# A change to a kernel

A Trainium2 kernel in raw Bass. Each change is traced through the code before it is run; then its result is given, and at the end why.

## The inputs

From the reference program:

~~~python
kernel_name = 'mk_hybrid_d1_jaxref_r8_8c02e3'
~~~

The reference program's inputs, by name, type and shape:

~~~text
L0_attn_a_x: float32 [8, 512, 128]
L0_attn_a_W_qkv: float32 [128, 384]
L0_attn_a_W_out: float32 [128, 128]
L0_attn_b_w_qkv: float32 [384, 128]
L0_attn_b_w_ky: float32 [128, 128]
L0_attn_b_w_proj: float32 [128, 128]
L0_ffn_sg_w: float32 [256, 128]
L0_ffn_su_w: float32 [256, 128]
L0_ffn_sd_w: float32 [128, 256]
L0_ffn_router_w: float32 [8, 128]
L0_ffn_routing_bias: float32 [8]
L0_ffn_wg: float32 [8, 256, 128]
L0_ffn_wu: float32 [8, 256, 128]
L0_ffn_wd: float32 [8, 128, 256]
~~~

## The kernel

This version passes the check below. Parts that the changes do not touch are left out, as marked.

~~~python
from contextlib import ExitStack
import numpy as np
import concourse.bass as bass
from concourse import mybir
F32 = mybir.dt.float32
F32R = mybir.dt.float32r
ALU = mybir.AluOpType
ACT = mybir.ActivationFunctionType
AX = mybir.AxisListType
B, T, D = 8, 512, 128
H, HD = 16, 8
TT = T // 128
E, INNER = 9, 256
IC = INNER // 128
ROUTED = E - 1
SCALE = HD ** -0.5
LN_EPS = 1e-5
EPS = 1e-6
CLIP_LO, CLIP_HI = float(np.exp(np.float32(-15.0))), float(np.exp(np.float32(15.0)))
ROPE_BASE = 500000.0
GROUPS = H // 4
PARTS = 4
HALF = H // 2
OW = HALF * HD + HALF
OT = 2 * OW
def shape_constants():
# ... lines 27 to 30 left out
    cos = np.tile(np.cos(emb), (1, H)).astype(np.float32)
    sin = np.tile(np.sin(emb) * sign, (1, H)).astype(np.float32)
# ... lines 33 to 42 left out
    tables["minus_low"] = np.tile(np.repeat(-rows, HD, axis=0), (4, 1))
    tables["choice_rank"] = np.tile(np.arange(ROUTED, 0, -1, dtype=np.float32), (128, TT))
    return {k: np.ascontiguousarray(v, dtype=np.float32).reshape(v.shape[0], -1) for k, v in tables.items()}
CONSTANTS = {"rope_q": 2 * T, "rope_k": 2 * TT * D, "identity": 128, "same_head": D, "head_mask": H,
             "minus_low": 2,
             "choice_rank": TT * ROUTED}
WEIGHTS = {"w_qk_rot": 2 * D, "w_qkv": 3 * D, "w_out": D, "b_q": GROUPS * 128, "b_ky": GROUPS * 128,
# ... lines 50 to 52 left out
def build(nc, x_in, ins, out):
    ctx = ExitStack()
    with ctx:
        def sb(name, shape, dtype=F32):
            return ctx.enter_context(nc.sbuf_tensor(name, shape, dtype))
        def sem(name):
            return ctx.enter_context(nc.semaphore(name))
        psum = ctx.enter_context(nc.psum_tensor("psum", [128, 8, 512], F32))
        def bank(n, width=512):
            return psum[:, n, 0:width]
        x_res = sb("x_res", [128, (B + 1) * TT * D])
        const = {k: sb(k, [128, w]) for k, w in CONSTANTS.items() if not k.startswith("rope")}
# ... lines 65 to 72 left out
        xT = sb("xT", [128, T])
        def xs(n, t=0, tiles=1):
            return x_res[:, bass.ds((n - 1) * (TT * D) + t * D, tiles * D)]
        starts = {engine: [] for engine in ("tensor", "vector", "scalar", "pool")}
        def signals(engine, prefix, passed=1.0, **steps):
            made = [(sem(f"{prefix}_{name}"), k) for name, k in steps.items()]
            starts[engine] += [(s, int(k * passed)) for s, k in made]
            return [s for s, _ in made]
        def start(eng, engine):
            for s, k in starts[engine]:
                eng.sem_inc(s, k)
        stacks = sb("stacks", [128, (H + 2 + GROUPS) * T], F32R)
        ring_a = sb("ring_a", [128, 8 * T])
        ring_b = sb("ring_b", [128, 8 * T])
        r_rows = sb("r_rows", [128, 2, GROUPS * T])
        values = sb("values", [128, TT, H, OW])
# ... lines 89 to 93 left out
        logit = sb("logit", [128, TT, ROUTED])
        route = sb("route", [128, 6, TT, ROUTED])
        best = sb("best", [128, 6, TT])
        gate_weight = sb("gate_weight", [128, TT, ROUTED])
        dram_r = nc.dram_tensor("r_scratch", (H, 128), F32, kind="Internal").ap()
        loaded_x0, loaded_x, loaded_first, loaded = (sem(k) for k in ("loaded_x0", "loaded_x", "loaded_first", "loaded"))
        setup = sem("setup")
        SETUP = 5 + 2 * TT
        first_loads = ["identity", "w_qkv", "w_qk_rot", "rope_q", "rope_k", "same_head", "w_out", "head_mask"]
        rest_loads = [k for k in [*const, *w] if k not in first_loads]
        class Norm:
            def __init__(self, name, used, used_count, used_before=0):
                self.used, self.used_count, self.used_before = used, used_count, used_before
                self.stats_done, self.mean_done, self.var_ready, self.hat_ready = signals(
                    "vector", name, stats_done=TT, mean_done=TT, var_ready=1, hat_ready=TT)
                self.rstd_ready, = signals("pool", name, rstd_ready=1)
                self.turned, = signals("tensor", name, turned=1)
                self.xT_ready, = signals("scalar", name, xT_ready=1)
                self.go = sem(f"{name}_go")
            def vector_stats(self, v, n):
                for t in range(TT):
                    nc.vector.bn_stats(stats[:, t, :], xs(n, t)).then_inc(self.stats_done, 1)
                v.wait_ge(self.stats_done, n * TT + TT)
                v.wait_ge(self.hat_ready, n * TT)
                v.sem_inc(self.go, 1)
                for t in range(TT):
                    nc.vector.bn_aggr(mean_var[:, t, :], stats[:, t, :]).then_inc(self.mean_done, 1)
                v.wait_ge(self.mean_done, n * TT + TT)
                nc.vector.tensor_scalar(var_eps[:], mean_var[:, :, 1], LN_EPS, None, ALU.add).then_inc(self.var_ready, 1)
            def pool_rstd(self, p, n):
                p.wait_ge(self.var_ready, n + 1)
                nc.gpsimd.tensor_tensor(rstd[:], var_eps[:], neg_half[:], ALU.pow).then_inc(self.rstd_ready, 1)
            def vector_hat(self, v, n):
                v.wait_ge(self.rstd_ready, n + 1)
                v.wait_ge(self.turned, n)
                for t in range(TT):
                    nc.vector.tensor_scalar(x_hat[:, t, :], xs(n, t), mean_var[:, t, 0:1], rstd[:, t:t + 1],
                                            ALU.subtract, ALU.mult).then_inc(self.hat_ready, 1)
            def tensor_turn(self, pe, n, to):
                pe.wait_ge(self.hat_ready, n * TT + TT)
                pe.wait_ge(self.xT_ready, n)
                for t in range(TT):
                    mm = nc.tensor.transpose(bank(to)[:, t * 128:(t + 1) * 128], x_hat[:, t, :], ident[:])
                mm.then_inc(self.turned, 1)
            def scalar_copy(self, a, n, frm):
                a.wait_ge(self.turned, n + 1)
                a.wait_ge(self.used, n * self.used_count - self.used_before)
                nc.scalar.copy(xT[:], bank(frm)).then_inc(self.xT_ready, 1)
        def num_den(first_bank):
            return psum[:, first_bank:first_bank + 2, :].rearrange("p b (t n) -> p (b t) n", t=2)
        def after(eng, previous):
            if previous:
                x_done, count, norm = previous
                eng.wait_ge(x_done, count)
                eng.wait_ge(norm.xT_ready, B + 2)
# ... lines 149 to 239 left out
        def attn_a_scalar(a):
            na.scalar_copy(a, 1, 6)
            with a.Fori(1, B + 1) as b:
                a.wait_ge(a_prod, 4 * b + 4)
                a.wait_ge(a_sum, b)
                nc.scalar.copy(v_ones[:, :, 0:D], psum[:, 2:2 + TT, D:2 * D]).then_inc(a_v, 1)
                for n, e in enumerate((q_exp, k_exp)):
                    a.wait_ge(a_min, 2 * b + n + 1)
                    nc.scalar.activation(e, e, ACT.Exp).then_inc(a_exp, 1)
                na.scalar_copy(a, b + 1, 6)
                a.wait_ge(a_oT, b + 1)
                a.wait_ge(a_y, b)
                nc.scalar.copy(oT[:], bank(7)).then_inc(a_oTc, 1)
        def attn_a_pool(p):
            na.pool_rstd(p, 1)
            with p.Fori(1, B + 1) as b:
                na.pool_rstd(p, b + 1)
        silu_out = ring_a[:, 0:IC * T].rearrange("p (c n) -> p c n", c=IC)
        hidden = ring_a[:, IC * T:3 * IC * T].rearrange("p (e c n) -> p e c n", e=2, c=IC)
        w_gate = w["w_gate"][:].rearrange("p (e c n) -> p e c n", e=E, c=IC)
        w_up = w["w_up"][:].rearrange("p (e c n) -> p e c n", e=E, c=IC)
        w_down = w["w_down"][:].rearrange("p (e c n) -> p e c n", e=E, c=IC)
        by_expert = lambda ap: ap.rearrange("p (t e) -> p t e", e=ROUTED)
        spread = lambda ap: ap.unsqueeze(2).broadcast_to([128, TT, ROUTED])
        EC = E * IC
        XC = 1 + ROUTED * TT
        LINKS = 17
        class Experts:
            def __init__(self, name, previous):
                self.previous = previous
                self.logits, self.gate_up, self.y = signals("tensor", name, logits=1, gate_up=EC, y=E)
                self.logit_ready, self.chain, self.weight_ready, self.hidden, self.x = signals(
                    "vector", name, logit_ready=1, chain=LINKS, weight_ready=1, hidden=EC, x=XC)
                self.exp_ready, self.silu = signals("scalar", name, exp_ready=1, silu=EC)
                self.norm = Norm(name, self.gate_up, EC)
                self.done = (self.x, (B + 1) * XC, self.norm)
            def tensor(self, pe):
                after(pe, self.previous)
                self.norm.tensor_turn(pe, 1, 6)
                with pe.Fori(1, B + 1) as b:
                    pe.wait_ge(self.norm.xT_ready, b + 1)
                    pe.wait_ge(self.logit_ready, b)
                    for t in range(TT):
                        mm = nc.tensor.matmul(psum[:, 7, t * ROUTED:(t + 1) * ROUTED], xT[:, t * 128:(t + 1) * 128],
                                              w["w_router"][:], start=True, stop=True)
                    mm.then_inc(self.logits, 1)
                    for e in range(E + 1):
                        if e < E:
                            for c in range(IC):
                                pe.wait_ge(self.hidden, b * EC + max(e * IC + c - 1, 0))
                                nc.tensor.matmul(bank(c), w_gate[:, e, c, :], xT[:], start=True, stop=True)
                                nc.tensor.matmul(bank(2 + c), w_up[:, e, c, :], xT[:], start=True,
                                                 stop=True).then_inc(self.gate_up, 1)
                        if e == E - 1:
                            self.norm.tensor_turn(pe, b + 1, 6)
                        if e > 0:
                            pe.wait_ge(self.hidden, b * EC + e * IC)
                            done = 0 if e < 3 else 1 + (e - 3) * TT
                            pe.wait_ge(self.x, b * XC + done)
                            for t in range(TT):
                                for c in range(IC):
                                    mm = nc.tensor.matmul(tiles(bank(4 + (e - 1) % 2))[:, t, :],
                                                          hidden[:, (e - 1) % 2, c, t * 128:(t + 1) * 128],
                                                          w_down[:, e - 1, c, :], start=c == 0, stop=c == IC - 1)
                            mm.then_inc(self.y, 1)
            def scalar(self, a):
                after(a, self.previous)
                self.norm.scalar_copy(a, 1, 6)
                with a.Fori(1, B + 1) as b:
                    a.wait_ge(self.logit_ready, b + 1)
                    nc.scalar.activation(route[:, 0], logit[:], ACT.Exp, scale=-1.0).then_inc(self.exp_ready, 1)
                    for e in range(E):
                        for c in range(IC):
                            a.wait_ge(self.gate_up, b * EC + e * IC + c + 1)
                            a.wait_ge(self.hidden, b * EC + max(e * IC + c - 1, 0))
                            nc.scalar.activation(silu_out[:, c, :], bank(c), ACT.Silu).then_inc(self.silu, 1)
                    self.norm.scalar_copy(a, b + 1, 6)
            def pool(self, p):
                after(p, self.previous)
                self.norm.pool_rstd(p, 1)
                with p.Fori(1, B + 1) as b:
                    self.norm.pool_rstd(p, b + 1)
            def routing(self, v, b):
                links = [0]
                def link(ins):
                    links[0] += 1
                    ins.then_inc(self.chain, 1)
                    v.wait_ge(self.chain, b * LINKS + links[0])
                v.wait_ge(self.logits, b + 1)
                v.wait_ge(self.exp_ready, b)
                nc.vector.tensor_tensor(logit[:], by_expert(bank(7, TT * ROUTED)), by_expert(w["router_bias"][:]),
                                        ALU.add).then_inc(self.logit_ready, 1)
                v.wait_ge(self.exp_ready, b + 1)
                prob, first, second, score = (route[:, k] for k in range(1, 5))
                left = route[:, 5]
                link(nc.vector.tensor_scalar(score, route[:, 0], 1.0, None, ALU.add))
                link(nc.vector.reciprocal(prob, score))
                link(nc.vector.tensor_reduce(best[:, 0], prob, AX.X, ALU.max))
                rank = by_expert(const["choice_rank"][:])
                for n, (p, chosen) in enumerate(((prob, first), (left, second))):
                    link(nc.vector.tensor_tensor(score, p, spread(best[:, 3 * n]), ALU.is_equal))
                    link(nc.vector.tensor_tensor(score, score, rank, ALU.mult))
                    link(nc.vector.tensor_reduce(best[:, 3 * n + 1], score, AX.X, ALU.max))
                    link(nc.vector.tensor_tensor(chosen, score, spread(best[:, 3 * n + 1]), ALU.is_equal))
                    if n == 0:
                        link(nc.vector.scalar_tensor_tensor(left, first, -2.0, prob, ALU.mult, ALU.add))
                        link(nc.vector.tensor_reduce(best[:, 3], left, AX.X, ALU.max))
                link(nc.vector.tensor_tensor(best[:, 2], best[:, 0], best[:, 3], ALU.add))
                link(nc.vector.reciprocal(best[:, 5], best[:, 2]))
                link(nc.vector.tensor_tensor(score, first, second, ALU.add))
                link(nc.vector.tensor_tensor(score, score, prob, ALU.mult))
                assert links[0] == LINKS, links
                nc.vector.tensor_tensor(gate_weight[:], score, spread(best[:, 5]), ALU.mult).then_inc(self.weight_ready, 1)
            def vector(self, v):
                after(v, self.previous)
                self.norm.vector_stats(v, 1)
                self.norm.vector_hat(v, 1)
                with v.Fori(1, B + 1) as b:
                    self.routing(v, b)
                    for e in range(E + 1):
                        if e < E:
                            for c in range(IC):
                                v.wait_ge(self.silu, b * EC + e * IC + c + 1)
                                if c == 0:
                                    v.wait_ge(self.y, b * E + max(e - 1, 0))
                                nc.vector.tensor_tensor(hidden[:, e % 2, c, :], bank(2 + c), silu_out[:, c, :],
                                                        ALU.mult).then_inc(self.hidden, 1)
                        if e == 4:
                            self.norm.vector_stats(v, b + 1)
                        if e == 6:
                            self.norm.vector_hat(v, b + 1)
                        if e > 0:
                            v.wait_ge(self.y, b * E + e)
                            y = tiles(bank(4 + (e - 1) % 2))
                            if e == 1:
                                nc.vector.tensor_tensor(xs(b, 0, TT), bank(4), xs(b, 0, TT), ALU.add).then_inc(self.x, 1)
                                v.wait_ge(self.weight_ready, b + 1)
                                continue
                            v.wait_ge(self.x, b * XC + 1 + (e - 2) * TT)
                            for t in range(TT):
                                nc.vector.scalar_tensor_tensor(xs(b, t), y[:, t, :], gate_weight[:, t, e - 2:e - 1],
                                                               xs(b, t), ALU.mult, ALU.add).then_inc(self.x, 1)
        UNITS = [(k, k) for k in range(TT)] + [(k, q) for k in range(TT) for q in range(k + 1, TT)]
        NA, NB = 2 * TT, len(UNITS) // 2
        KA, KB = NA * GROUPS, NB * GROUPS
        TICKS = "B0 A0 A1 B1 A2 A3 B2 A4 A5 B3 A6 B4 A7".split()
        NT = len(TICKS)
        assert [t for t in TICKS if t[0] == "A"] == [f"A{i}" for i in range(NA)]
        A_STEPS = [(3, 0), (0, 0), (3, 1), (0, 1), (2, 0), (1, 0), (2, 1), (1, 1)]
        BUILD = {0: 0, 7: 1, 10: 2}
        HALVES = {1: (3, 0), 2: (3, 1), 3: (4, 0), 4: (4, 1), 5: (0, 0), 6: (0, 1), 8: (1, 0), 9: (1, 1), 11: (2, 0), 12: (2, 1)}
        LOGS = {2: 0, 5: 1, 8: 2, 11: 3}
        RING = 4
        head_q = stacks[:, 0:H * T].rearrange("p (h n) -> p h n", h=H)
        stack_ky = stacks[:, H * T:(H + 2) * T].rearrange("p (g n) -> p g n", g=2)
        stack_k = stacks[:, (H + 2) * T:].rearrange("p (g n) -> p g n", g=GROUPS)
        high = sb("high", [128, T], F32R)
        stack_q = sb("stack_q", [128, T], F32R)
        exps = ring_a[:].rearrange("p (r a n) -> p r a n", r=RING, a=2)
        ring = ring_b[:].rearrange("p (r n) -> p r n", r=RING)
        half_sums = sb("half_sums", [OW, 2, T])
        exp_sums, exp_sums_eps, r_tok = (sb(k, [128, TT, 4]) for k in ("exp_sums", "exp_sums_eps", "r_tok"))
        r_rowsT = sb("r_rowsT", [TT * 4, 128])
        class LogAttention:
            def __init__(self, previous):
                self.previous = previous
                (self.v_product, self.b_score, self.sum_b, self.num, self.oT, self.y) = signals(
                    "tensor", "b", v_product=1, b_score=KB, sum_b=KB, num=1, oT=1, y=1)
                self.a_score, = signals("tensor", "b", passed=1 / 2, a_score=KA)
                self.r_turned, = signals("tensor", "b", passed=3 / 4, r_turned=4)
                self.stack_product, = signals("tensor", "b", passed=1 / 4, stack_product=3 * GROUPS)
                (self.v_ready, self.ratio, self.den, self.rec, self.o, self.x) = signals(
                    "vector", "b", v_ready=TT, ratio=KB, den=1, rec=1, o=2, x=1)
                self.clip, self.exp_sum = signals("vector", "b", passed=1 / 2, clip=KA, exp_sum=KA)
                self.sum_eps, self.r_ready = signals("vector", "b", passed=3 / 4, sum_eps=4, r_ready=4)
                self.stack, self.head_q = signals("vector", "b", passed=1 / 4, stack=3 * GROUPS, head_q=H)
                self.abs, self.ln, self.half_ready, self.oTc = signals(
                    "scalar", "b", abs=KB, ln=KB, half_ready=2, oTc=1)
                self.exp, = signals("scalar", "b", passed=1 / 2, exp=KA)
                self.r_copied, = signals("scalar", "b", passed=3 / 4, r_copied=4)
                self.high, = signals("scalar", "b", passed=1 / 4, high=3 * GROUPS)
                self.mask_a, = signals("pool", "b", passed=1 / 2, mask_a=KA)
                self.mask_b, = signals("pool", "b", mask_b=2 * GROUPS)
                self.stored, self.spread = sem("b_stored"), sem("b_spread")
                self.norm = Norm("b", self.stack_product, 3 * GROUPS, 3 * (GROUPS - 1))
                self.go, self.sync_go = sem("b_mask_go"), sem("b_sync_go")
                self.done = (self.x, B + 1, self.norm)
            def spreads(self, b, s):
                return 16 * (4 * (b - 1) + s + 2)
            def build_product(self, pe, b, s, piece):
                if (s, piece) == (0, 0):
                    pe.wait_ge(self.x, b)
                if (s, piece) == (1, 0):
                    pe.wait_ge(self.norm.xT_ready, b + 2)
                pe.wait_ge(self.stack, b * 3 * GROUPS + 3 * s + piece)
                g = (s + 3) % GROUPS
# ... lines 436 to 513 left out
            def tensor(self, pe):
                after(pe, self.previous)
                self.norm.tensor_turn(pe, 1, 7)
                self.tensor_slot(pe, 0, 1, stage_b=False, stage_a=False, chain=False)
                self.tensor_slot(pe, 0, 2, stage_b=False, chain=False)
                self.tensor_slot(pe, 0, 3, stage_b=False)
                with pe.Fori(1, B + 1) as b:
                    pe.wait_ge(self.r_copied, b * 4)
                    pe.wait_ge(self.oTc, b)
                    for t in range(TT):
                        mm = nc.tensor.matmul(tiles(bank(7))[:, t, :], xT[:, t * 128:(t + 1) * 128],
                                              w["b_v"][:], start=True, stop=True)
                    mm.then_inc(self.v_product, 1)
                    for s in range(GROUPS):
                        self.tensor_slot(pe, b, s)
                    for i in (3, 4):
                        for m in range(2):
                            self.weighted_values(pe, b, GROUPS - 1, i, m)
                    pe.wait_ge(self.half_ready, 2 * b + 2)
                    for t in range(TT):
                        for half in range(2):
                            mm = nc.tensor.transpose(num_den(5)[:, t, half * OW:(half + 1) * OW],
                                                     half_sums[:, half, t * 128:(t + 1) * 128], ident[0:OW, 0:OW])
                    mm.then_inc(self.num, 1)
                    pe.wait_ge(self.o, 2 * b + 2)
                    pe.wait_ge(self.r_copied, b * 4 + 4)
                    for t in range(TT):
                        mm = nc.tensor.transpose(tiles(bank(7))[:, t, :], o_tok[:, t, :], ident[:])
                    mm.then_inc(self.oT, 1)
                    pe.wait_ge(self.oTc, b + 1)
                    pe.wait_ge(self.stack, (b + 1) * 3 * GROUPS)
                    for t in range(TT):
                        mm = nc.tensor.matmul(tiles(bank(4))[:, t, :], oT[:, t * 128:(t + 1) * 128], w["b_proj"][:],
                                              start=True, stop=True)
                    mm.then_inc(self.y, 1)
# ... lines 549 to 552 left out
            def scalar_slot(self, a, b, s, stage_b=True, stage_a=True, chain=True):
                for t, tick in enumerate(TICKS):
# ... lines 555 to 562 left out
                    if kind == "B" and stage_b:
# ... lines 564 to 566 left out
                        nc.scalar.activation(ring[:, step % RING, :].rearrange("p (a n) -> p a n", a=2),
                                             psum[:, first:first + 2, :], ACT.Abs, scale=SCALE).then_inc(self.abs, 1)
                    if t in BUILD:
                        a.wait_ge(self.stack_product, b * 3 * GROUPS + 3 * s + BUILD[t] + 1)
                        nc.scalar.copy(high[:], bank(4)).then_inc(self.high, 1)
                    if t == 4 and chain:
                        a.wait_ge(self.r_turned, b * 4 + s + 1)
                        if stage_b:
                            a.wait_ge(self.stored, self.spreads(b, s) - 16)
                        nc.scalar.copy(r_rowsT[:], psum[0:TT * 4, 7, 0:128]).then_inc(self.r_copied, 1)
                    if not stage_b:
                        continue
# ... lines 579 to 590 left out
            def scalar(self, a):
                after(a, self.previous)
                nc.scalar.preload_act_table_set("natural_log_exp_and_others")
                self.norm.scalar_copy(a, 1, 7)
                self.scalar_slot(a, 0, 1, stage_b=False, stage_a=False, chain=False)
                self.scalar_slot(a, 0, 2, stage_b=False, chain=False)
                self.scalar_slot(a, 0, 3, stage_b=False)
                with a.Fori(1, B + 1) as b:
                    for s in range(GROUPS):
                        self.scalar_slot(a, b, s)
                    self.logarithm(a, b, GROUPS - 1, NB - 1)
                    self.copy_half(a, b, 1)
                    a.wait_ge(self.oT, b + 1)
                    a.wait_ge(self.y, b)
                    nc.scalar.copy(oT[:], bank(7)).then_inc(self.oTc, 1)
            def build_stack(self, v, b, s, piece):
                g = (s + 3) % GROUPS
                v.wait_ge(self.high, b * 3 * GROUPS + 3 * s + piece + 1)
                if piece == 1:
                    v.wait_ge(self.a_score, b * KA + s * NA)
                if piece == 2:
                    v.wait_ge(self.b_score, b * KB + s * NB)
                out = (stack_q[:], stack_ky[:, s % 2, :], stack_k[:, g, :])[piece]
                nc.vector.scalar_tensor_tensor(out, high[:].bitcast(F32), const["minus_low"][:, min(piece, 1):min(piece, 1) + 1],
                                               bank(4), ALU.mult, ALU.add).then_inc(self.stack, 1)
                if piece == 0:
                    v.wait_ge(self.stack, b * 3 * GROUPS + 3 * s + 1)
                    v.wait_ge(self.b_score, b * KB + s * NB)
                    for j in range(4):
                        rows = slice(32 * j, 32 * (j + 1))
                        nc.vector.tensor_copy(head_q[rows, 4 * g + j, :], stack_q[rows, :].bitcast(F32)
                                              ).then_inc(self.head_q, 1)
            def sum_exps(self, v, b, s, i):
                qb, pair = A_STEPS[i]
# ... lines 625 to 627 left out
            def vector_slot(self, v, b, s, stage_b=True, stage_a=True, chain=True):
                if chain:
                    self.sum_exps(v, b, s - 1, NA - 1)
                    v.wait_ge(self.exp_sum, b * KA + s * NA)
                    nc.vector.tensor_scalar(exp_sums_eps[:], exp_sums[:], EPS, None, ALU.add).then_inc(self.sum_eps, 1)
                    v.wait_ge(self.sum_eps, b * 4 + s + 1)
                    v.wait_ge(self.r_turned, b * 4 + s)
                    nc.vector.reciprocal(r_tok[:], exp_sums_eps[:]).then_inc(self.r_ready, 1)
                for t, tick in enumerate(TICKS):
                    kind, i = tick[0], int(tick[1])
                    if kind == "A" and stage_a:
                        e = exps[:, i % RING, :, 0:(A_STEPS[i][0] + 1) * 128]
                        v.wait_ge(self.exp, b * KA + s * NA + i + 1)
                        nc.vector.tensor_scalar(e, e, CLIP_HI, CLIP_LO, ALU.min, ALU.max).then_inc(self.clip, 1)
                        if i > 0:
                            self.sum_exps(v, b, s, i - 1)
                    if kind == "B" and stage_b:
                        step = s * NB + i
                        v.wait_ge(self.abs, b * KB + step + 1)
                        if i == 0:
                            v.wait_ge(self.spread, self.spreads(b, s) - 16)
                        for m, (kb, qb) in enumerate(UNITS[2 * i:2 * i + 2]):
                            part = ring[:, step % RING, m * T:(m + 1) * T]
                            ins = nc.vector.scalar_tensor_tensor(part, part, EPS, r_rows[:, s % 2, qb * T:(qb + 1) * T],
                                                                 ALU.add, ALU.mult)
                        ins.then_inc(self.ratio, 1)
                    if t - 1 in BUILD:
                        self.build_stack(v, b, s, BUILD[t - 1])
                    if not stage_b:
                        continue
                    if t == 2 and s == 0:
                        self.norm.vector_stats(v, b + 1)
                    if t == 6 and s == 0:
                        self.norm.vector_hat(v, b + 1)
            def vector(self, v):
                after(v, self.previous)
                self.norm.vector_stats(v, 1)
                self.norm.vector_hat(v, 1)
                self.vector_slot(v, 0, 1, stage_b=False, stage_a=False, chain=False)
                self.vector_slot(v, 0, 2, stage_b=False, chain=False)
                self.vector_slot(v, 0, 3, stage_b=False)
                with v.Fori(1, B + 1) as b:
                    v.wait_ge(self.v_product, b + 1)
                    v.wait_ge(self.sum_b, b * KB)
                    for t in range(TT):
                        for half in range(2):
                            dst = values[:, t, half * HALF:(half + 1) * HALF, :].rearrange("p h n -> p (h n)")
                            dst = diagonal(dst)
                            ins = nc.vector.tensor_copy(dst, psum[:, 7, t * D + half * HALF * HD:
                                                                  t * D + (half + 1) * HALF * HD]
                                                        .rearrange("p (h d) -> p h d", d=HD))
                        ins.then_inc(self.v_ready, 1)
                    for s in range(GROUPS):
                        self.vector_slot(v, b, s)
                    v.wait_ge(self.num, b + 1)
                    halves = num_den(5)[:, :, 0:OT].rearrange("p t (a n) -> p t a n", a=2)
                    nc.vector.tensor_scalar(den[:].rearrange("p t (a h) -> p t a h", a=2),
                                            halves[:, :, :, HALF * HD:OW], EPS, None, ALU.add).then_inc(self.den, 1)
                    v.wait_ge(self.den, b + 1)
                    nc.vector.reciprocal(rec[:], den[:]).then_inc(self.rec, 1)
                    v.wait_ge(self.rec, b + 1)
                    v.wait_ge(self.oT, b)
                    for half in range(2):
                        lo, hi = half * HALF, (half + 1) * HALF
                        nc.vector.tensor_tensor(
                            o_tok[:, :, lo * HD:hi * HD].rearrange("p t (h d) -> p t h d", d=HD),
                            halves[:, :, half, 0:HALF * HD].rearrange("p t (h d) -> p t h d", d=HD),
                            rec[:, :, lo:hi].unsqueeze(3).broadcast_to([128, TT, HALF, HD]),
                            ALU.mult).then_inc(self.o, 1)
                    v.wait_ge(self.mask_a, (b + 1) * KA)
                    v.wait_ge(self.y, b + 1)
                    nc.vector.tensor_tensor(xs(b, 0, TT), bank(4), xs(b, 0, TT), ALU.add).then_inc(self.x, 1)
            def pool_slot(self, p, b, s, stage_b=True):
                for tick in "A0 A1 B0 A2 A3 B1 A4 A5 A6 A7".split():
                    kind, i = tick[0], int(tick[1])
                    if kind == "A":
                        p.wait_ge(self.clip, b * KA + s * NA + i + 1)
                        p.sem_inc(self.go, 1)
                        qb = A_STEPS[i][0]
                        e = exps[:, i % RING, :, qb * 128:(qb + 1) * 128]
                        nc.gpsimd.affine_select(out=e, in_=e, pattern=[[0, 2], [-1, 128]], compare_op=ALU.is_ge,
                                                fill=0.0, base=0, channel_multiplier=1).then_inc(self.mask_a, 1)
                    elif stage_b:
                        p.wait_ge(self.ln, b * KB + s * NB + i + 1)
                        p.sem_inc(self.go, 1)
                        r = ring[:, (s * NB + i) % RING, :].rearrange("p (u n) -> p u n", n=128)
                        nc.gpsimd.affine_select(out=r, in_=r, pattern=[[0, 8], [1, 128]], compare_op=ALU.is_ge,
                                                fill=0.0, base=0, channel_multiplier=-1).then_inc(self.mask_b, 1)
                    if tick == "A3" and stage_b and s == 0:
                        self.norm.pool_rstd(p, b + 1)
            def pool(self, p):
                after(p, self.previous)
                self.norm.pool_rstd(p, 1)
                self.pool_slot(p, 0, 2, stage_b=False)
                self.pool_slot(p, 0, 3, stage_b=False)
                with p.Fori(1, B + 1) as b:
                    for s in range(GROUPS):
                        self.pool_slot(p, b, s)
            def spread_r(self, sp, b, s, first=False):
                if not first:
                    sp.wait_ge(self.spread, self.spreads(b, s) - 16)
                    sp.sem_inc(self.sync_go, 1)
                sp.wait_ge(self.r_copied, b * 4 + s + 1)
# ... lines 731 to 754 left out
        def _(s):
# ... lines 756 to 771 left out
            with s.Fori(1, B + 1) as b:
# ... lines 773 to 775 left out
                s.sem_inc(store_go, 1)
                s.dma_start(target, source).then_inc(stored, 16)
            s.wait_ge(stored, 16 * B)
        @block.gpsimd
        def _(p):
            start(p, "pool")
            nc.gpsimd.memset(neg_half[:], -0.5).then_inc(setup, 1)
            nc.gpsimd.memset(x_res[:, B * TT * D:], 0.0).then_inc(setup, 1)
            nc.gpsimd.memset(v_ones[:, :, D:D + 1], 1.0).then_inc(setup, 1)
            nc.gpsimd.memset(values[:], 0.0).then_inc(setup, 1)
            nc.gpsimd.memset(head_q.bitcast(F32), 0.0).then_inc(setup, 1)
            p.wait_ge(setup, 5)
            for half in range(2):
                for t in range(TT):
                    block_of = values[:, t, half * HALF:(half + 1) * HALF, :].rearrange("p h n -> p (h n)")
                    nc.gpsimd.memset(bass.AP(block_of.tensor, block_of.offset + HALF * HD,
                                             [block_of.ap[0], [OW + 1, HALF], [1, 1]]), 1.0).then_inc(setup, 1)
            attn_a_pool(p)
            ffn_1.pool(p)
# ... lines 795 to 809 left out
        def _(a):
            start(a, "scalar")
            a.wait_ge(setup, SETUP)
            attn_a_scalar(a)
            ffn_1.scalar(a)
            log_attn.scalar(a)
            ffn_2.scalar(a)
        @block.tensor
        def _(pe):
            start(pe, "tensor")
            pe.wait_ge(setup, SETUP)
            pe.wait_ge(loaded_first, 16 * len(first_loads))
            attn_a_tensor(pe)
            pe.wait_ge(loaded, 16 * len(rest_loads))
# ... lines 824 to 826 left out
def lay_out(inputs):
    w_qkv = inputs["L0_attn_a_W_qkv"]
    turned = np.arange(D).reshape(H, 2, HD // 2)[:, ::-1].reshape(-1)
    stacked = np.tile(np.arange(D).reshape(H, 1, HD), (1, PARTS, 1)).reshape(-1)
# ... lines 831 to 835 left out
    laid = {
# ... lines 837 to 848 left out
        "router_bias": np.tile(inputs["L0_ffn_routing_bias"], (128, TT)),
    }
    return {k: np.ascontiguousarray(v) for k, v in laid.items()}
def kernel(**inputs):
# ... lines 853 to 857 left out
    dram = {k: nc.dram_tensor(f"in_{k}", a.shape, mybir.dt.from_np(a.dtype), kind="ExternalInput").ap()
            for k, a in arrays.items()}
    out = nc.dram_tensor("out", (B * T, D), F32, kind="ExternalOutput").ap()
# ... lines 861 to 864 left out
~~~

## The check

Each version is built for the chip and then run in the instruction-level simulator with its race detector on. The run must end, and the outputs must be finite and agree with the reference within bounds. A version can fail by a data race, a semaphore race, a deadlock, NaN or inf, wrong values, a read of memory that it has not written, or a refusal by the build. The simulator fills memory that was never written with NaN and refuses most reads of bytes that still belong to an earlier tile. The race detector takes semaphore waits and drains, with what follows from them, as order. Queue order serves between TensorE's matmuls and transposes, except in the row-tile case below; on another engine it does not order a compute instruction's write after an earlier compute instruction's read, whatever the distance. It also counts as data races, when nothing orders them, two engines on one PSUM bank and 32-partition quadrant, reads included; two matmuls from different row tiles of one tiling mode into one bank and quadrant; and two Pool instructions in which different Q7 cores both read or both write the same 16 partitions, the cores being counted from each operand's start partition. A wait on an engine's compute instruction covers its earlier compute instructions. Most reads of SBUF or PSUM bytes last written under another tensor's name are refused, padding included.

## Change 1, to the kernel above

~~~diff
--- before.py
+++ after.py
@@ -76,12 +76,13 @@
         starts = {engine: [] for engine in ("tensor", "vector", "scalar", "pool")}
         def signals(engine, prefix, passed=1.0, **steps):
             made = [(sem(f"{prefix}_{name}"), k) for name, k in steps.items()]
-            starts[engine] += [(s, int(k * passed)) for s, k in made]
+            starts[engine] += [(s, int(k * passed)) for s, k in made if passed]
             return [s for s, _ in made]
         def start(eng, engine):
             for s, k in starts[engine]:
                 eng.sem_inc(s, k)
         stacks = sb("stacks", [128, (H + 2 + GROUPS) * T], F32R)
+        x_high, x_low = (sb(k, [128, T], F32R)[:] for k in ("x_high", "x_low"))
         ring_a = sb("ring_a", [128, 8 * T])
         ring_b = sb("ring_b", [128, 8 * T])
         r_rows = sb("r_rows", [128, 2, GROUPS * T])
@@ -98,7 +99,7 @@
         dram_r = nc.dram_tensor("r_scratch", (H, 128), F32, kind="Internal").ap()
         loaded_x0, loaded_x, loaded_first, loaded = (sem(k) for k in ("loaded_x0", "loaded_x", "loaded_first", "loaded"))
         setup = sem("setup")
-        SETUP = 5 + 2 * TT
+        SETUP = 4 + 2 * TT
         first_loads = ["identity", "w_qkv", "w_qk_rot", "rope_q", "rope_k", "same_head", "w_out", "head_mask"]
         rest_loads = [k for k in [*const, *w] if k not in first_loads]
         class Norm:
@@ -256,8 +257,9 @@
                 na.pool_rstd(p, b + 1)
         silu_out = ring_a[:, 0:IC * T].rearrange("p (c n) -> p c n", c=IC)
         hidden = ring_a[:, IC * T:3 * IC * T].rearrange("p (e c n) -> p e c n", e=2, c=IC)
-        w_gate = w["w_gate"][:].rearrange("p (e c n) -> p e c n", e=E, c=IC)
-        w_up = w["w_up"][:].rearrange("p (e c n) -> p e c n", e=E, c=IC)
+        w_parts = stacks[:, 0:4 * E * INNER].rearrange("p (g a e c n) -> p g a e c n", g=2, a=2, e=E, c=IC)
+        w_whole = [w[k][:].rearrange("p (e c n) -> p e c n", e=E, c=IC) for k in ("w_gate", "w_up")]
+        PRODUCTS = ((0, 0), (0, 1), (1, 0))
         w_down = w["w_down"][:].rearrange("p (e c n) -> p e c n", e=E, c=IC)
         by_expert = lambda ap: ap.rearrange("p (t e) -> p t e", e=ROUTED)
         spread = lambda ap: ap.unsqueeze(2).broadcast_to([128, TT, ROUTED])
@@ -270,12 +272,19 @@
                 self.logits, self.gate_up, self.y = signals("tensor", name, logits=1, gate_up=EC, y=E)
                 self.logit_ready, self.chain, self.weight_ready, self.hidden, self.x = signals(
                     "vector", name, logit_ready=1, chain=LINKS, weight_ready=1, hidden=EC, x=XC)
-                self.exp_ready, self.silu = signals("scalar", name, exp_ready=1, silu=EC)
-                self.norm = Norm(name, self.gate_up, EC)
+                self.exp_ready, self.silu, self.x_high = signals("scalar", name, exp_ready=1, silu=EC, x_high=1)
+                self.x_low, = signals("vector", name, x_low=1)
+                self.w_high, self.w_low = signals("scalar", name, passed=0, w_high=1)[0], signals(
+                    "vector", name, passed=0, w_low=1)[0]
+                self.norm = Norm(name, self.logits, 1)
                 self.done = (self.x, (B + 1) * XC, self.norm)
+            def tensor_turn(self, pe, n):
+                pe.wait_ge(self.x_low, n)
+                self.norm.tensor_turn(pe, n, 6)
             def tensor(self, pe):
                 after(pe, self.previous)
-                self.norm.tensor_turn(pe, 1, 6)
+                self.tensor_turn(pe, 1)
+                pe.wait_ge(self.w_low, 2 * E)
                 with pe.Fori(1, B + 1) as b:
                     pe.wait_ge(self.norm.xT_ready, b + 1)
                     pe.wait_ge(self.logit_ready, b)
@@ -283,15 +292,19 @@
                         mm = nc.tensor.matmul(psum[:, 7, t * ROUTED:(t + 1) * ROUTED], xT[:, t * 128:(t + 1) * 128],
                                               w["w_router"][:], start=True, stop=True)
                     mm.then_inc(self.logits, 1)
+                    pe.wait_ge(self.x_high, b + 1)
+                    pe.wait_ge(self.x_low, b + 1)
                     for e in range(E + 1):
                         if e < E:
                             for c in range(IC):
                                 pe.wait_ge(self.hidden, b * EC + max(e * IC + c - 1, 0))
-                                nc.tensor.matmul(bank(c), w_gate[:, e, c, :], xT[:], start=True, stop=True)
-                                nc.tensor.matmul(bank(2 + c), w_up[:, e, c, :], xT[:], start=True,
-                                                 stop=True).then_inc(self.gate_up, 1)
+                                for g in range(2):
+                                    for n, (wp, xp) in enumerate(PRODUCTS):
+                                        mm = nc.tensor.matmul(bank(2 * g + c), w_parts[:, g, wp, e, c, :],
+                                                              (x_high, x_low)[xp], start=n == 0, stop=n == 2)
+                                mm.then_inc(self.gate_up, 1)
                         if e == E - 1:
-                            self.norm.tensor_turn(pe, b + 1, 6)
+                            self.tensor_turn(pe, b + 1)
                         if e > 0:
                             pe.wait_ge(self.hidden, b * EC + e * IC)
                             done = 0 if e < 3 else 1 + (e - 3) * TT
@@ -302,9 +315,16 @@
                                                           hidden[:, (e - 1) % 2, c, t * 128:(t + 1) * 128],
                                                           w_down[:, e - 1, c, :], start=c == 0, stop=c == IC - 1)
                             mm.then_inc(self.y, 1)
+            def scalar_parts(self, a, n):
+                self.norm.scalar_copy(a, n, 6)
+                a.wait_ge(self.gate_up, n * EC)
+                nc.scalar.copy(x_high, bank(6)).then_inc(self.x_high, 1)
             def scalar(self, a):
                 after(a, self.previous)
-                self.norm.scalar_copy(a, 1, 6)
+                for e in range(E):
+                    for g in range(2):
+                        nc.scalar.copy(w_parts[:, g, 0, e], w_whole[g][:, e]).then_inc(self.w_high, 1)
+                self.scalar_parts(a, 1)
                 with a.Fori(1, B + 1) as b:
                     a.wait_ge(self.logit_ready, b + 1)
                     nc.scalar.activation(route[:, 0], logit[:], ACT.Exp, scale=-1.0).then_inc(self.exp_ready, 1)
@@ -313,49 +333,71 @@
                             a.wait_ge(self.gate_up, b * EC + e * IC + c + 1)
                             a.wait_ge(self.hidden, b * EC + max(e * IC + c - 1, 0))
                             nc.scalar.activation(silu_out[:, c, :], bank(c), ACT.Silu).then_inc(self.silu, 1)
-                    self.norm.scalar_copy(a, b + 1, 6)
+                    self.scalar_parts(a, b + 1)
             def pool(self, p):
                 after(p, self.previous)
                 self.norm.pool_rstd(p, 1)
                 with p.Fori(1, B + 1) as b:
                     self.norm.pool_rstd(p, b + 1)
-            def routing(self, v, b):
-                links = [0]
-                def link(ins):
-                    links[0] += 1
+            def routing(self, v, b, links):
+                for n in links:
+                    if n == 0:
+                        v.wait_ge(self.exp_ready, b + 1)
+                    else:
+                        v.wait_ge(self.chain, b * LINKS + n)
+                    prob, first, second, score = (route[:, k] for k in range(1, 5))
+                    left = route[:, 5]
+                    rank = by_expert(const["choice_rank"][:])
+                    k, (source, chosen) = (0, (prob, first)) if n < 9 else (3, (left, second))
+                    tt = nc.vector.tensor_tensor
+                    if n == 0:
+                        ins = nc.vector.tensor_scalar(score, route[:, 0], 1.0, None, ALU.add)
+                    elif n == 1:
+                        ins = nc.vector.reciprocal(prob, score)
+                    elif n in (2, 8):
+                        if n == 8:
+                            k, source = 3, left
+                        ins = nc.vector.tensor_reduce(best[:, k], source, AX.X, ALU.max)
+                    elif n in (3, 9):
+                        ins = tt(score, source, spread(best[:, k]), ALU.is_equal)
+                    elif n in (4, 10):
+                        ins = tt(score, score, rank, ALU.mult)
+                    elif n in (5, 11):
+                        ins = nc.vector.tensor_reduce(best[:, k + 1], score, AX.X, ALU.max)
+                    elif n in (6, 12):
+                        ins = tt(chosen, score, spread(best[:, k + 1]), ALU.is_equal)
+                    elif n == 7:
+                        ins = nc.vector.scalar_tensor_tensor(left, first, -2.0, prob, ALU.mult, ALU.add)
+                    elif n == 13:
+                        ins = tt(best[:, 2], best[:, 0], best[:, 3], ALU.add)
+                    elif n == 14:
+                        ins = nc.vector.reciprocal(best[:, 5], best[:, 2])
+                    elif n == 15:
+                        ins = tt(score, first, second, ALU.add)
+                    elif n == 16:
+                        ins = tt(score, score, prob, ALU.mult)
+                    else:
+                        tt(gate_weight[:], score, spread(best[:, 5]), ALU.mult).then_inc(self.weight_ready, 1)
+                        continue
                     ins.then_inc(self.chain, 1)
-                    v.wait_ge(self.chain, b * LINKS + links[0])
-                v.wait_ge(self.logits, b + 1)
-                v.wait_ge(self.exp_ready, b)
-                nc.vector.tensor_tensor(logit[:], by_expert(bank(7, TT * ROUTED)), by_expert(w["router_bias"][:]),
-                                        ALU.add).then_inc(self.logit_ready, 1)
-                v.wait_ge(self.exp_ready, b + 1)
-                prob, first, second, score = (route[:, k] for k in range(1, 5))
-                left = route[:, 5]
-                link(nc.vector.tensor_scalar(score, route[:, 0], 1.0, None, ALU.add))
-                link(nc.vector.reciprocal(prob, score))
-                link(nc.vector.tensor_reduce(best[:, 0], prob, AX.X, ALU.max))
-                rank = by_expert(const["choice_rank"][:])
-                for n, (p, chosen) in enumerate(((prob, first), (left, second))):
-                    link(nc.vector.tensor_tensor(score, p, spread(best[:, 3 * n]), ALU.is_equal))
-                    link(nc.vector.tensor_tensor(score, score, rank, ALU.mult))
-                    link(nc.vector.tensor_reduce(best[:, 3 * n + 1], score, AX.X, ALU.max))
-                    link(nc.vector.tensor_tensor(chosen, score, spread(best[:, 3 * n + 1]), ALU.is_equal))
-                    if n == 0:
-                        link(nc.vector.scalar_tensor_tensor(left, first, -2.0, prob, ALU.mult, ALU.add))
-                        link(nc.vector.tensor_reduce(best[:, 3], left, AX.X, ALU.max))
-                link(nc.vector.tensor_tensor(best[:, 2], best[:, 0], best[:, 3], ALU.add))
-                link(nc.vector.reciprocal(best[:, 5], best[:, 2]))
-                link(nc.vector.tensor_tensor(score, first, second, ALU.add))
-                link(nc.vector.tensor_tensor(score, score, prob, ALU.mult))
-                assert links[0] == LINKS, links
-                nc.vector.tensor_tensor(gate_weight[:], score, spread(best[:, 5]), ALU.mult).then_inc(self.weight_ready, 1)
+            def vector_parts(self, v, n):
+                v.wait_ge(self.x_high, n + 1)
+                nc.vector.tensor_tensor(x_low, bank(6), x_high.bitcast(F32), ALU.subtract).then_inc(self.x_low, 1)
             def vector(self, v):
                 after(v, self.previous)
                 self.norm.vector_stats(v, 1)
                 self.norm.vector_hat(v, 1)
+                for e in range(E):
+                    for g in range(2):
+                        v.wait_ge(self.w_high, 2 * e + g + 1)
+                        nc.vector.tensor_tensor(w_parts[:, g, 1, e], w_whole[g][:, e], w_parts[:, g, 0, e].bitcast(F32),
+                                                ALU.subtract).then_inc(self.w_low, 1)
+                self.vector_parts(v, 1)
                 with v.Fori(1, B + 1) as b:
-                    self.routing(v, b)
+                    v.wait_ge(self.logits, b + 1)
+                    v.wait_ge(self.exp_ready, b)
+                    nc.vector.tensor_tensor(logit[:], by_expert(bank(7, TT * ROUTED)), by_expert(w["router_bias"][:]),
+                                            ALU.add).then_inc(self.logit_ready, 1)
                     for e in range(E + 1):
                         if e < E:
                             for c in range(IC):
@@ -364,6 +406,9 @@
                                     v.wait_ge(self.y, b * E + max(e - 1, 0))
                                 nc.vector.tensor_tensor(hidden[:, e % 2, c, :], bank(2 + c), silu_out[:, c, :],
                                                         ALU.mult).then_inc(self.hidden, 1)
+                                if e < 2:
+                                    n = e * IC + c
+                                    self.routing(v, b, range((LINKS + 1) * n // 4, (LINKS + 1) * (n + 1) // 4))
                         if e == 4:
                             self.norm.vector_stats(v, b + 1)
                         if e == 6:
@@ -379,6 +424,8 @@
                             for t in range(TT):
                                 nc.vector.scalar_tensor_tensor(xs(b, t), y[:, t, :], gate_weight[:, t, e - 2:e - 1],
                                                                xs(b, t), ALU.mult, ALU.add).then_inc(self.x, 1)
+                        if e == E - 1:
+                            self.vector_parts(v, b + 1)
         UNITS = [(k, k) for k in range(TT)] + [(k, q) for k in range(TT) for q in range(k + 1, TT)]
         NA, NB = 2 * TT, len(UNITS) // 2
         KA, KB = NA * GROUPS, NB * GROUPS
@@ -393,13 +440,14 @@
         head_q = stacks[:, 0:H * T].rearrange("p (h n) -> p h n", h=H)
         stack_ky = stacks[:, H * T:(H + 2) * T].rearrange("p (g n) -> p g n", g=2)
         stack_k = stacks[:, (H + 2) * T:].rearrange("p (g n) -> p g n", g=GROUPS)
-        high = sb("high", [128, T], F32R)
-        stack_q = sb("stack_q", [128, T], F32R)
+        high, stack_q = x_high, x_low
         exps = ring_a[:].rearrange("p (r a n) -> p r a n", r=RING, a=2)
         ring = ring_b[:].rearrange("p (r n) -> p r n", r=RING)
         half_sums = sb("half_sums", [OW, 2, T])
         exp_sums, exp_sums_eps, r_tok = (sb(k, [128, TT, 4]) for k in ("exp_sums", "exp_sums_eps", "r_tok"))
         r_rowsT = sb("r_rowsT", [TT * 4, 128])
+        def zero_stacks(eng, engine, heads, zeroed):
+            engine.memset(head_q[:, heads[0]:heads[1], :].bitcast(F32), 0.0).then_inc(zeroed, 1)
         class LogAttention:
             def __init__(self, previous):
                 self.previous = previous
@@ -421,6 +469,7 @@
                 self.mask_a, = signals("pool", "b", passed=1 / 2, mask_a=KA)
                 self.mask_b, = signals("pool", "b", mask_b=2 * GROUPS)
                 self.stored, self.spread = sem("b_stored"), sem("b_spread")
+                self.zeroed_pool, self.zeroed_vector = sem("b_zeroed_pool"), sem("b_zeroed_vector")
                 self.norm = Norm("b", self.stack_product, 3 * GROUPS, 3 * (GROUPS - 1))
                 self.go, self.sync_go = sem("b_mask_go"), sem("b_sync_go")
                 self.done = (self.x, B + 1, self.norm)
@@ -568,7 +617,7 @@
                                              psum[:, first:first + 2, :], ACT.Abs, scale=SCALE).then_inc(self.abs, 1)
                     if t in BUILD:
                         a.wait_ge(self.stack_product, b * 3 * GROUPS + 3 * s + BUILD[t] + 1)
-                        nc.scalar.copy(high[:], bank(4)).then_inc(self.high, 1)
+                        nc.scalar.copy(high, bank(4)).then_inc(self.high, 1)
                     if t == 4 and chain:
                         a.wait_ge(self.r_turned, b * 4 + s + 1)
                         if stage_b:
@@ -610,8 +659,8 @@
                     v.wait_ge(self.a_score, b * KA + s * NA)
                 if piece == 2:
                     v.wait_ge(self.b_score, b * KB + s * NB)
-                out = (stack_q[:], stack_ky[:, s % 2, :], stack_k[:, g, :])[piece]
-                nc.vector.scalar_tensor_tensor(out, high[:].bitcast(F32), const["minus_low"][:, min(piece, 1):min(piece, 1) + 1],
+                out = (stack_q, stack_ky[:, s % 2, :], stack_k[:, g, :])[piece]
+                nc.vector.scalar_tensor_tensor(out, high.bitcast(F32), const["minus_low"][:, min(piece, 1):min(piece, 1) + 1],
                                                bank(4), ALU.mult, ALU.add).then_inc(self.stack, 1)
                 if piece == 0:
                     v.wait_ge(self.stack, b * 3 * GROUPS + 3 * s + 1)
@@ -663,6 +712,9 @@
                 after(v, self.previous)
                 self.norm.vector_stats(v, 1)
                 self.norm.vector_hat(v, 1)
+                zero_stacks(v, nc.vector, (H // 2, H), self.zeroed_vector)
+                v.wait_ge(self.zeroed_vector, 1)
+                v.wait_ge(self.zeroed_pool, 1)
                 self.vector_slot(v, 0, 1, stage_b=False, stage_a=False, chain=False)
                 self.vector_slot(v, 0, 2, stage_b=False, chain=False)
                 self.vector_slot(v, 0, 3, stage_b=False)
@@ -718,6 +770,7 @@
             def pool(self, p):
                 after(p, self.previous)
                 self.norm.pool_rstd(p, 1)
+                zero_stacks(p, nc.gpsimd, (0, H // 2), self.zeroed_pool)
                 self.pool_slot(p, 0, 2, stage_b=False)
                 self.pool_slot(p, 0, 3, stage_b=False)
                 with p.Fori(1, B + 1) as b:
@@ -783,8 +836,7 @@
             nc.gpsimd.memset(x_res[:, B * TT * D:], 0.0).then_inc(setup, 1)
             nc.gpsimd.memset(v_ones[:, :, D:D + 1], 1.0).then_inc(setup, 1)
             nc.gpsimd.memset(values[:], 0.0).then_inc(setup, 1)
-            nc.gpsimd.memset(head_q.bitcast(F32), 0.0).then_inc(setup, 1)
-            p.wait_ge(setup, 5)
+            p.wait_ge(setup, 4)
             for half in range(2):
                 for t in range(TT):
                     block_of = values[:, t, half * HALF:(half + 1) * HALF, :].rearrange("p h n -> p (h n)")
~~~

### Trace

1. The hunks in order.
 - `signals`: `if passed` drops start increments for `passed=0`. `x_high`, `x_low` are new [128, 512] F32R tensors. `SETUP` goes from 13 to 12.
 - `w_gate`/`w_up` views are replaced by `w_parts` in `stacks` (columns 0 to 9216) and `w_whole` (a view of `w["w_gate"]`, `w["w_up"]`). `PRODUCTS` lists three products.
 - Experts: semaphores `x_high`, `x_low`, `w_high`, `w_low`; `Norm` now uses `logits`, count 1.
 - Experts tensor: turn waits on `x_low`; three matmuls per gate/up product, banks 0 to 3.
 - Experts scalar: 18 copies of weights into `w_parts`, then `scalar_parts` reading bank 6.
 - Experts vector: 18 subtracts, `vector_parts`, `routing` cut into 18 links spread over e = 0, 1.
 - Log attention: `high`, `stack_q` become `x_high`, `x_low`; `head_q` is zeroed at the start of the stage by Pool (heads 0-7) and Vector (heads 8-15); the setup memset goes.

2. Space and shapes. 4·9·256 = 9216 columns fit in 22·512 = 11264. Each `[:, g, a, e]` slice is [128, 2, 128], as is `w_whole[g][:, e]`. The two new tensors replace the removed `high` and `stack_q` of equal size, so SBUF does not grow. F32R outputs come from a ScalarE copy and a VectorE subtract, both with one PSUM input at most. Moving width is 512 into one bank, `start=n == 0`, `stop=n == 2`; the groups g = 0 and g = 1 use banks c and 2+c, so no accumulation group shares a bank. Closed.

3. Setup count. Pool does four memsets, waits `setup` 4, then 2·TT = 8 more memsets: 12 in total, equal to `SETUP`. Closed by that sum.

4. Semaphore starts. `logits` starts at 1, `gate_up` at 18, `x_high` and `x_low` at 1, `w_high` and `w_low` at 0. First `scalar_parts(a, 1)`: `turned` >= 2, `logits` >= 1, `gate_up` >= 18 all pass after the first turn. It raises `x_high` to 2; `vector_parts(v, 1)` waits 2 and raises `x_low` to 2; the tensor loop at b = 1 waits both at 2. At the end of trip b = 1, `scalar_parts(a, 2)` waits `gate_up` >= 36, reached by that trip's 18 products. At b = 8 the same waits are 9·18 = 162, and `x_low` ends at 10. No cycle: the turn at e = 8 needs `x_low` >= b + 1, already there, and `hat_ready` from e = 6.

5. Can `vector_parts` at e = 8 block the silu stream? By then Vector has issued the `hidden` products of e = 8, so Scalar's last silus can finish and Scalar goes on to the parts. Tensor's turn precedes its y of e = 7 and does not need later vector work. No deadlock.

6. Overwrite of `x_high`/`x_low` while TensorE reads them. The `x_high` write waits `gate_up` n·EC, every product of the trip; the `x_low` write follows through `x_high`. `xT` now has only the router as reader, hence `logits`, count 1. Closed by `a.wait_ge(self.gate_up, n * EC)`.

7. Bank 6: Scalar reads it twice, Vector reads it after `x_high`, and the next transpose waits `x_low` >= n. At the stage end, is the last Vector read ordered before log attention? `vector_parts` stands at e = 8 and the e = 9 update raises `self.x` afterwards; the `after` wait on the final x count covers it. Closed.

8. Routing ranges: 18·n//4 gives 0-4, 4-9, 9-13, 13-18. Link 8 uses k = 3 and `left`; links 9 to 12 use k = 3; link 17 waits `chain` b·17 + 17 and raises `weight_ready`. Seventeen chain increments per trip, matching `LINKS`. `weight_ready` is awaited at e = 1, after all links are issued. The next trip's first write of `score` is after that wait. Closed.

9. Zeroing. `w_parts` covers heads 0-15 (columns 0 to 8192) and `stack_ky` (8192 to 9216). Pool and Vector zero after `after(...)`, whose final x count follows y and hence all TensorE products. Vector waits both `zeroed` semaphores before its first `head_q` copy. `stack_ky` is written by `build_stack` before use. Bytes keep the name `stacks`. `log_attn` appears once, so the unpassed `zeroed` semaphores need no offset. Closed.

10. The weight reads. Who writes `w["w_gate"]` and `w["w_up"]`, and what orders the new readers after it? They are not in `first_loads`, so they belong to `rest_loads`, whose DMAs are counted on `loaded`. TensorE has `pe.wait_ge(loaded, 16 * len(rest_loads))` between `attn_a_tensor(pe)` and the expert stage. Formerly TensorE alone read these two tensors, so that wait sufficed. Now `nc.scalar.copy(w_parts[:, g, 0, e], w_whole[g][:, e])` on ScalarE reads them.

11. ScalarE's printed program is `start`, `a.wait_ge(setup, SETUP)`, `attn_a_scalar(a)`, `ffn_1.scalar(a)`. The printed `attn_a_scalar` waits on `a_prod`, `a_sum`, `a_min`, `a_oT`, `a_y` and norm signals, never on `loaded`. Next comes `after(a, self.previous)`, which, if a previous stage is given, waits for that stage's x count and its `xT_ready`. Then the copies start, ahead of `self.scalar_parts(a, 1)`, so not even the first turn of this stage stands in front.

12. Could an indirect chain reach `loaded`? TensorE's wait comes after all of `attn_a_tensor`, so what TensorE signalled inside that stage does not carry it. Its first later signal is the expert turn, which the copies do not wait for. Attention's own constants are all in `first_loads`. Left out: `attn_a_vector`, the Vector block's opening, `load`, `sync`; a wait on `loaded` inside Vector's attention stage would carry over through the x count, but nothing printed suggests one, and the separate first/rest split argues against it. The Trainium skill's DMA page says two DMAs through the same engine are not ordered and that only the full completion semaphore tells that data has landed. `loaded_x` or `loaded_first` reached says nothing of `rest_loads`.

13. Vector's subtract reads `w_whole[g][:, e]` too. It waits only `w_high`, which inherits the same missing order; a wait on `loaded` in Vector's unseen lines may or may not cover this second reader. It would not help ScalarE unless placed before attention's last x signal.

14. Weighing. Eight attention trips probably leave the load time to land, so the values may well be right and unwritten bytes are less likely to be seen. The detector, however, counts order only, and the DMA write of `w_gate` against the ScalarE copy has none in the printed lines. Other places closed. Forecast: a data race between the `rest_loads` DMAs and the first weight copy on ScalarE; the remaining doubt is the unseen lines.

Verdict before the run: it fails with a data race (chance of passing: 15 in 100).

### Result

The version failed with a data race.

~~~text
RaceCondition: Single-core race (core 0)
READ(w_gate) without proper synchronization with prior op WRITE(w_gate) that updates loaded to 128, but this READ only waited on loaded >= 0. The prior op is SDMA packets on HWDGE queue of SP (qSPDynamicHW) engines 0,1,2,3,4,5,6,7,8,9,10,11,12,13,14,15 (#23 on engine 0).
Prior Instruction I-75 :  SP DMACopy out=[dt.float32@w_gate_set:[[2304, 128], [1, 2304]]] in=[dt.float32@in_w_gate_set:[[2304, 128], [1, 2304]]] queue=qSPDynamicHW mode=Copy oob_is_err=True cce_op=AluOpType.bypass single_packet=False ant_dge_precooked=True  update:S[loaded]+=16
Current Instruction I-2238 : ACT TensorCopy wait:S[a_xT_ready]>=10 out=[dt.float32r@stacks_set:[[11264, 128], [1, 256]]] in=[dt.float32@w_gate_set:[[2304, 128], [1, 256]]]  update:S[f1_w_high]++1
Prior Instruction Traceback:
  File 
~~~

## Trying a fix

Steps 10 to 12 hold. I-75 is the SP load of `w_gate` that brings `loaded` to 128; I-2238, the ACT copy raising `f1_w_high`, waits `a_xT_ready` >= 10 and knows `loaded` >= 0. ScalarE needs the full wait; Vector's subtract inherits it through `w_high`.

~~~diff
--- before.py
+++ after.py
@@ -864,4 +864,5 @@
             a.wait_ge(setup, SETUP)
             attn_a_scalar(a)
+            a.wait_ge(loaded, 16 * len(rest_loads))
             ffn_1.scalar(a)
             log_attn.scalar(a)
~~~

The wait asks for every load in `rest_loads`, so all 18 copies follow the writes of `w_gate` and `w_up`, in `ffn_2` too. Each Vector subtract follows its copy through `w_high`. The count is the one TensorE already awaits before it enters the expert stage, so a deadlock is unlikely. The remaining risk is a fault hidden behind this first one, in left-out lines or in the accuracy of the three F32R products. Chance of passing: 85 in 100.

The patched version passed the check.

The run confirms that the ScalarE wait closes the reported race and that no further fault shows in the simulator; the patched version was not run on a chip. The patch cures the fault. It gives up the start of the weight copies before the whole of `rest_loads` has landed, where they read `w_gate` and `w_up` alone; the loads share one count. Nothing printed shows another place to mend.

## Why change 1 failed

The deciding rule is in the Trainium skill's DMA page: the full semaphore increment tells that data has landed. Before the change the printed reads of these weights were TensorE matmuls, behind that engine's own wait on `loaded`. A chip has the same gap: a late load would put stale bytes into the high parts. Eight attention trips probably leave the load time to land (not run).

The trace in hindsight. The forecast was right, by the real cause, and steps 10 to 12 decided it. The recounted numbers hold: SETUP 12, `gate_up` 36 and 162, `x_low` 10, chain links 17. Step 12 left open whether unseen lines of `attn_a_vector` wait on `loaded`; the message settles that no such order reached the copy. Step 13's doubt about a wait of VectorE's own remains, but the patched version does not need one, since `w_high` carries the order. Step 14's view that the values may well be right was not tested.

To carry over. When a change gives another engine a read of a DMA-loaded tensor, check that this engine waits on the load's semaphore itself or inherits the wait from a signal raised after it; a wait on the former reader's queue does not by itself order another engine.
